# A change to a kernel

A Trainium2 kernel in raw Bass. Each change is traced through the code before it is run; then its result is given, and at the end why.

## The inputs

From the reference program:

~~~python
kernel_name = 'mk_adaln_d1_jaxref_r8_d3ca7a'
~~~

The reference program's inputs, by name, type and shape:

~~~text
L0_attn_x: float32 [4, 512, 128]
L0_attn_Wq: float32 [128, 128]
L0_attn_bq: float32 [128]
L0_attn_Wk: float32 [128, 128]
L0_attn_bk: float32 [128]
L0_attn_Wv: float32 [128, 128]
L0_attn_bv: float32 [128]
L0_ffn_gate_w: float32 [128, 8]
L0_ffn_gate_b: float32 [8]
L0_ffn_w1: float32 [8, 128, 256]
L0_ffn_b1: float32 [8, 256]
L0_ffn_w2: float32 [8, 128, 256]
L0_ffn_b2: float32 [8, 256]
L0_ffn_wg: float32 [8, 256, 256]
L0_ffn_bg: float32 [8, 256]
L0_ffn_w3: float32 [8, 256, 128]
L0_ffn_b3: float32 [8, 128]
L0_c: float32 [4, 128]
L0_wmod: float32 [128, 768]
~~~

## The kernel

This version passes the check below. Parts that the changes do not touch are left out, as marked.

~~~python
from contextlib import ExitStack
import concourse.bass as bass
from concourse import mybir
ALU = mybir.AluOpType
ACT = mybir.ActivationFunctionType
AX_X = mybir.AxisListType.X
F32 = mybir.dt.float32
F32R = mybir.dt.float32r
BF16 = mybir.dt.bfloat16
I32 = mybir.dt.int32
U32 = mybir.dt.uint32
P = 128
RING = 3
NEG = -1e30
EPS = 1e-5
def adaln_block(nc, x_in, wq_in, bq_in, wk_in, bk_in, wv_in, bv_in, gate_w_in, gate_b_in,
                w1_in, b1_in, w2_in, b2_in, wg_in, bg_in, w3_in, b3_in, c_in, wmod_in, out):
    B, T, D = x_in.shape
    E, _, F = w1_in.shape
    assert D == P and T % P == 0 and E == 8 and F == 2 * P
    J = T // P
    NB = B * J
    FC = F // P
    K2 = 2
    NR = NB * K2
    NT = (B * T * K2) // P + E - 1
    NT += -NT % RING
    NBIAS = 3 * F + D
    SCALE = 1.0 / float(D) ** 0.5
    SCORE_AT = [0, 512, 1024, 896]
    SCORES = 1280
    assert J == 4 and T == 512
    gate_rows = nc.dram_tensor("gate_rows", (B, 2, D), F32).ap()
    h2_rows = nc.dram_tensor("h2_rows", (B * T, D), F32).ap()
    y_rows = nc.dram_tensor("y_rows", (NR * P, D), F32).ap()
# ... lines 36 to 41 left out
    with ExitStack() as ctx:
        def sb(name, shape, dt=F32):
            return ctx.enter_context(nc.sbuf_tensor(name, shape, dt))
        def sem(name):
            return ctx.enter_context(nc.semaphore(name))
        psum = ctx.enter_context(nc.psum_tensor("psum", [P, 8, 512], F32))
        scores_ps = psum[:, 4:7, :].rearrange("p a n -> p (a n)")
        tiny = 320
# ... lines 50 to 52 left out
        before = sb("before", [P, P], BF16)
# ... lines 54 to 71 left out
        bqk = sb("bqk", [P, 2])
        bv_bc = sb("bv_bc", [P, P])
        gate_w = sb("gate_w", [P, E])
        gate_b = sb("gate_b", [P, E])
        raw = sb("raw", [P, NR * D])
        W12_HI, W12_LO, WG_HI, WG_LO = 0, 2 * F, 4 * F, (4 + FC) * F
        W3_AT = (4 + 2 * FC) * F
        BIAS_AT = W3_AT + FC * D
        REC = BIAS_AT + NBIAS
# ... lines 81 to 84 left out
        ga = sb("ga", [P, B, P])
# ... lines 86 to 88 left out
        mv = sb("mv", [P, 2, NB, 2])
        ln_v = sb("ln_v", [P, 2, NB])
        rs0 = sb("rs0", [P, 2, NB])
        newt_a = sb("newt_a", [P, 2, NB])
        newt_b = sb("newt_b", [P, 2, NB])
        rstd = sb("rstd", [P, 2, NB])
        nmr = sb("nmr", [P, 2, NB])
        norms = sb("norms", [P, 2, 2, J, P])
        xn, xn2 = norms[:, 0], norms[:, 1]
        ht = sb("ht", [P, T])
        ht_hi = sb("ht_hi", [P, T], F32R)
        ht_lo = sb("ht_lo", [P, T], F32R)
        qk_hi = sb("qk_hi", [P, 2, T], F32R)
        qk_lo = sb("qk_lo", [P, 2, T], F32R)
        v = sb("v", [P, 2, J, P])
        ex = sb("ex", [P, SCORES])
        mx = sb("mx", [P, 1])
        gmx = sb("gmx", [1, 1])
        nbias = sb("nbias", [P, 1])
        rowsum = sb("rowsum", [P, 1])
        rinv = sb("rinv", [P, 1])
        att = sb("att", [P, J, P])
        h2 = sb("h2", [P, 2, J, P])
        h2t = sb("h2t", [P, T])
        logits = sb("logits", [P, NB, E])
# ... lines 114 to 132 left out
        tile_f = sb("tile_f", [P, NR])
        lane_i = sb("lane_i", [P, NR], I32)
        lane_f = sb("lane_f", [P, NR])
        lane_hot = sb("lane_hot", [P, NR, P], BF16)
        tile_hot = ex[:, 0:NR * NT].rearrange("p (n t) -> p n t", t=NT)
        row_val = norms[:, :, :, :, :].rearrange("p a b j d -> p (a b j d)")[:, 0:NR * NT].bitcast(BF16) \
            .rearrange("p (n a t) -> p n a t", a=2, t=NT)
# ... lines 140 to 161 left out
        x_loaded = [sem(f"x_loaded{b}") for b in range(B)]
# ... lines 163 to 181 left out
        gates_loaded = sem("gates_loaded")
# ... lines 183 to 185 left out
        w_lo_ready = sem("w_lo_ready")
        var1_ready = sem("var1_ready")
        rs1_ready = sem("rs1_ready")
        norm1_step = sem("norm1_step")
        xn_ready = sem("xn_ready")
        xt_ps_ready = sem("xt_ps_ready")
        ht_ready = sem("ht_ready")
# ... lines 193 to 195 left out
        qk_hi_ready = sem("qk_hi_ready")
        qk_lo_ready = sem("qk_lo_ready")
        v_ps_ready = sem("v_ps_ready")
        v_ready = sem("v_ready")
        scores_ready = sem("scores_ready")
        mx_ready = sem("mx_ready")
        mx_t_ready = sem("mx_t_ready")
        gmx_ready = sem("gmx_ready")
        gmx_bc_ready = sem("gmx_bc_ready")
        nbias_ready = sem("nbias_ready")
        exp_done = sem("exp_done")
        pv_ready = sem("pv_ready")
        total_ready = sem("total_ready")
        rinv_ready = sem("rinv_ready")
        att_ready = sem("att_ready")
        x1_ready = sem("x1_ready")
        var2_ready = sem("var2_ready")
        rs2_ready = sem("rs2_ready")
        norm2_ready = sem("norm2_ready")
        xn2_ready = sem("xn2_ready")
        h2_ps_ready = sem("h2_ps_ready")
        h2_ready = sem("h2_ready")
        h2_stored = [sem(f"h2_stored{n}") for n in range(2)]
        x2t_ps_ready = sem("x2t_ps_ready")
        h2t_ready = sem("h2t_ready")
        logits_ps_ready = sem("logits_ps_ready")
        logits_ready = sem("logits_ready")
# ... lines 223 to 255 left out
        NCH = 4
        CH = E // NCH
        def weights(n):
            es = slice(n % NCH * CH, n % NCH * CH + CH)
            full = raw[:, :].rearrange("p (e n) -> p e n", e=E)[:, es]
            hi, lo = (W12_HI, W12_LO) if n < NCH else (WG_HI, WG_LO)
            return full, rec[:, es, hi:hi + 2 * F], rec[:, es, lo:lo + 2 * F]
# ... lines 263 to 315 left out
        def _(pool):
            steps = [0]
            def done(ins):
                steps[0] += 1
                ins.then_inc(const_step, 1)
                pool.wait_ge(const_step, steps[0])
# ... lines 322 to 339 left out
            nc.gpsimd.tensor_copy(kb_f[:], kb_i[:]).then_inc(iota_ready, 1)
            def weights_lo(n):
                pool.wait_ge(w12_loaded if n < NCH else wg_loaded, 32)
                pool.wait_ge(w_hi_ready, n + 1)
                full, hi, lo = weights(n)
                nc.gpsimd.tensor_tensor(lo, full, hi.bitcast(F32), ALU.subtract).then_inc(w_lo_ready, 1)
            rows = slice(J, NB)
            mv1, r0, na, nb_ = mv[:, 0, rows], rs0[:, 0, rows], newt_a[:, 0, rows], newt_b[:, 0, rows]
            step = nc.gpsimd
            pool.wait_ge(rs1_ready, 2)
            pool.wait_ge(var1_ready, 2)
            step.tensor_scalar(na, mv1[:, :, 1], EPS, None, ALU.add).then_inc(norm1_step, 1)
            pool.wait_ge(norm1_step, 1)
            step.tensor_tensor(nb_, na, r0, ALU.mult).then_inc(norm1_step, 1)
            pool.wait_ge(norm1_step, 2)
            step.tensor_tensor(na, nb_, r0, ALU.mult).then_inc(norm1_step, 1)
            pool.wait_ge(norm1_step, 3)
            step.tensor_scalar(nb_, na, -0.5, 1.5, ALU.mult, ALU.add).then_inc(norm1_step, 1)
            pool.wait_ge(norm1_step, 4)
            step.tensor_tensor(rstd[:, 0, rows], nb_, r0, ALU.mult).then_inc(norm1_step, 1)
            pool.wait_ge(norm1_step, 5)
            step.tensor_tensor(na, mv1[:, :, 0], rstd[:, 0, rows], ALU.mult).then_inc(norm1_step, 1)
            pool.wait_ge(norm1_step, 6)
            step.tensor_scalar(nmr[:, 0, rows], na, -1.0, None, ALU.mult).then_inc(norm1_step, 1)
            pool.wait_ge(norm1_step, 7)
            def normalise1(b):
                if b >= 2:
                    pool.wait_ge(xt_ps_ready, b - 1)
                for j in range(J):
                    n = b * J + j
                    ins = step.tensor_scalar(xn[:, b % 2, j], x[:, b, j], rstd[:, 0, n:n + 1], nmr[:, 0, n:n + 1],
                                             ALU.mult, ALU.add)
                ins.then_inc(xn_ready, 1)
            normalise1(1)
            normalise1(2)
            weights_lo(0)
            weights_lo(1)
            normalise1(3)
            for n in range(2, 2 * NCH):
                weights_lo(n)
            def gather(t):
                if t >= RING:
                    pool.wait_ge(m_xt_ps, t - RING + 1)
                nc.gpsimd.indirect_dma_start(
                    xg[:, t % RING], None, h2_rows,
                    bass.IndirectOffsetOnAxis(tok_i[:, t:t + 1].bitcast(U32), axis=0)).then_inc(gathered[t % RING], 16)
            def scatter(t):
                pool.wait_ge(m_y, t + 1)
                nc.gpsimd.indirect_dma_start(
                    y_rows, bass.IndirectOffsetOnAxis(row_i[:, t:t + 1].bitcast(U32), axis=0),
                    y[:, t % RING], None, bounds_check=NR * P - 1, oob_is_err=False).then_inc(scattered[t % RING], 16)
            pool.wait_ge(rows_idx_ready, 1)
            for n in range(2):
                pool.wait_ge(h2_stored[n], 16 * (B // 2))
            ahead = RING + 2
            for t in range(ahead):
# ... lines 396 to 401 left out
            def __init__(self, engine):
                self.engine = engine
                self.regs = [engine.alloc_register(f"rec_of_slot{r}") for r in range(RING)]
                self.held = {}
            def load(self, slot, t):
                self.engine.reg_load(self.regs[slot], te[0:1, bass.ds(t, 1)])
                self.held[slot] = self.engine.snap(self.regs[slot], min_val=0, max_val=(E - 1) * REC)
            def hold(self):
                for r in (2, 1, 0):
                    self.held[r] = self.engine.snap(self.regs[r], min_val=0, max_val=(E - 1) * REC)
            def cut(self, slot, at, n):
                return rec_all[:, bass.ds(self.held[slot] + at, n)]
        def pipeline(engine, step):
            last = NT // RING - 1
            step(-1, 1, True, True, False, False)
            step(-1, 2, True, True, True, False)
            for slot in range(RING):
                step(0, slot, True, True, True, True)
            with engine.Fori(1, last, 1) as turn:
                for slot in range(RING):
                    step(turn, slot, True, True, True, True)
            step(last, 0, True, False, True, True)
            step(last, 1, False, False, True, True)
            step(last, 2, False, False, False, True)
        @block.scalar
        def _(act):
            ac = nc.scalar.activation
            act.wait_ge(c_loaded, 16)
            ac(cs[:], c_sb[:], ACT.Silu).then_inc(silu_c_done, 1)
            nc.scalar.preload_act_table_set("natural_log_exp_and_others")
            lns = [0]
            def rsqrt_guess(layer, blocks, done):
                if lns[0] == 0:
                    act.wait_ge(consts_ready, 1)
                lns[0] += 1
                ac(ln_v[:, layer, blocks], mv[:, layer, blocks, 1], ACT.Ln, bias=eps_col[:, 0:1]).then_inc(act_step, 1)
                act.wait_ge(act_step, lns[0])
                ac(rs0[:, layer, blocks], ln_v[:, layer, blocks], ACT.Exp, scale=-0.5).then_inc(done, 1)
            def ht_take(b):
                act.wait_ge(xt_ps_ready, b + 1)
                if b == 0:
                    act.wait_ge(mod_ready, 1)
                else:
                    act.wait_ge(v_ps_ready, b)
                for h, done in ((ht_hi, ht_hi_ready), (ht, ht_ready)):
                    ac(h[:], psum[:, 0], ACT.Identity, bias=mod_t[:, 0, b:b + 1], scale=mod_t[:, 1, b:b + 1]) \
                        .then_inc(done, 1)
            def qk_round(b, n):
                act.wait_ge(qk_ps_ready, 2 * b + n + 1)
                if b == 0 and n == 0:
                    act.wait_ge(small_loaded, 80)
                if b >= 1 and n == 0:
                    act.wait_ge(scores_ready, b)
                ac(qk_hi[:, n], psum[:, 1 + n], ACT.Identity, bias=bqk[:, n:n + 1]).then_inc(qk_hi_ready, 1)
            def exps(b):
                act.wait_ge(nbias_ready, b + 1)
                if b >= 1:
                    act.wait_ge(total_ready, b)
                ac(ex[:], scores_ps[:, 0:SCORES], ACT.Exp, bias=nbias[:, 0:1], scale=SCALE,
                   accum_out=rowsum[:, 0:1]).then_inc(exp_done, 1)
            def weights_hi(n):
                act.wait_ge(w12_loaded if n < NCH else wg_loaded, 32)
                full, hi, _ = weights(n)
                ac(hi, full, ACT.Copy).then_inc(w_hi_ready, 1)
            def guess2(b):
                act.wait_ge(var2_ready, b + 1)
                rsqrt_guess(1, slice(b * J, b * J + J), rs2_ready)
            def normalise2(b):
                act.wait_ge(norm2_ready, b + 1)
                if b >= 2:
                    act.wait_ge(x2t_ps_ready, b - 1)
                for j in range(J):
                    n = b * J + j
                    ins = ac(xn2[:, b % 2, j], x[:, b, j], ACT.Identity, bias=nmr[:, 1, n:n + 1],
                             scale=rstd[:, 1, n:n + 1])
                ins.then_inc(xn2_ready, 1)
            def h2t_take(b):
                act.wait_ge(x2t_ps_ready, b + 1)
                ac(h2t[:], psum[:, 7], ACT.Identity, bias=mod_t[:, 2, b:b + 1], scale=mod_t[:, 3, b:b + 1]) \
                    .then_inc(h2t_ready, 1)
            def h2_take(b):
                act.wait_ge(h2_ps_ready, b + 1)
                if b >= 2:
                    act.wait_ge(h2_stored[b % 2], 16 * (b // 2))
                ac(h2[:, b % 2], psum[:, 0].rearrange("p (j d) -> p j d", j=J), ACT.Copy).then_inc(h2_ready, 1)
            act.wait_ge(var1_ready, 1)
            rsqrt_guess(0, slice(0, J), rs1_ready)
            act.wait_ge(var1_ready, 2)
            rsqrt_guess(0, slice(J, NB), rs1_ready)
            ht_take(0)
            qk_round(0, 0)
            qk_round(0, 1)
            weights_hi(0)
            weights_hi(1)
            for b in range(B):
                if b + 1 < B:
                    ht_take(b + 1)
                if b >= 1:
                    h2t_take(b - 1)
                if b + 1 < B:
                    qk_round(b + 1, 0)
                exps(b)
                if b + 1 < B:
                    qk_round(b + 1, 1)
                if b >= 1:
                    h2_take(b - 1)
                if b == 0:
                    weights_hi(2)
                    weights_hi(3)
                guess2(b)
                if b >= 2:
                    weights_hi(NCH + b - 2)
                normalise2(b)
            h2t_take(B - 1)
            h2_take(B - 1)
            weights_hi(NCH + 2)
            weights_hi(NCH + 3)
            act.wait_ge(gap_ready, 1)
            ac(gap_e[:], gap[:], ACT.Exp).then_inc(gap_e_ready, 1)
            nc.scalar.preload_act_table_set("silu_and_others")
            def xt_round(count):
                act.wait_ge(m_xt_ps, count)
                ac(xt_hi[:], psum[:, 0, 0:P], ACT.Copy).then_inc(m_xt_hi, 1)
            def step(turn, slot, up, nxt, mid, down):
                i = turn * RING + (slot + 2)
                if nxt:
                    xt_round(i + 2)
                if down:
                    act.wait_ge(m_st_ps, i - 1)
                    ac(st[:], psum[:, 4, 0:F], ACT.Copy).then_inc(m_st, 1)
                if up:
                    act.wait_ge(m_zt_ps, i + 1)
                    ac(zt_hi[:], psum[:, 2, 0:F], ACT.Copy).then_inc(m_zt_hi, 1)
                if mid:
                    act.wait_ge(m_gs, i)
                    ac(s[:], gs[:], ACT.Silu).then_inc(m_s, 1)
            xt_round(1)
            pipeline(act, step)
            for b in range(B):
                act.wait_ge(y_loaded[b], 16)
                for j in range(J):
                    n = b * J + j
# ... lines 544 to 546 left out
        def _(dve):
            vec = nc.vector
            steps = [0]
            def done(ins):
                steps[0] += 1
                ins.then_inc(dve_step, 1)
                dve.wait_ge(dve_step, steps[0])
            def over_j(t, b):
                return t[:, b].unsqueeze(1).to_broadcast([P, J, P])
            def variances(layer, blocks, done_sem):
                for n in blocks:
                    ins = vec.bn_stats(stats[:, layer, n], x[:, n // J, n % J])
                done(ins)
                for n in blocks:
                    ins = vec.bn_aggr(mv[:, layer, n], stats[:, layer, n])
                ins.then_inc(done_sem, 1)
            def refine(layer, b, rs_ready):
                ns = slice(b * J, b * J + J)
                r0, na, nb_ = rs0[:, layer, ns], newt_a[:, layer, ns], newt_b[:, layer, ns]
                dve.wait_ge(rs_ready, b + 1)
                done(vec.scalar_tensor_tensor(out=na, in0=mv[:, layer, ns, 1], scalar=EPS, in1=r0,
                                              op0=ALU.add, op1=ALU.mult))
                done(vec.scalar_tensor_tensor(out=nb_, in0=na, scalar=-0.5, in1=r0, op0=ALU.mult, op1=ALU.mult))
                done(vec.scalar_tensor_tensor(out=rstd[:, layer, ns], in0=nb_, scalar=1.5, in1=r0,
                                              op0=ALU.add, op1=ALU.mult))
                return vec.scalar_tensor_tensor(out=nmr[:, layer, ns], in0=mv[:, layer, ns, 0], scalar=-1.0,
                                                in1=rstd[:, layer, ns], op0=ALU.mult, op1=ALU.mult)
            def ht_rest(b):
                dve.wait_ge(ht_ready, b + 1)
                vec.tensor_tensor(ht_lo[:], ht[:], ht_hi[:].bitcast(F32), ALU.subtract).then_inc(ht_lo_ready, 1)
            def qkv_take(b):
                for n in range(2):
                    dve.wait_ge(qk_hi_ready, 2 * b + n + 1)
                    vec.scalar_tensor_tensor(out=qk_lo[:, n], in0=psum[:, 1 + n], scalar=bqk[:, n:n + 1],
                                             in1=qk_hi[:, n].bitcast(F32), op0=ALU.add, op1=ALU.subtract) \
                        .then_inc(qk_lo_ready, 1)
                dve.wait_ge(v_ps_ready, b + 1)
                if b >= 2:
                    dve.wait_ge(pv_ready, b - 1)
                vec.tensor_tensor(v[:, b % 2], psum[:, 3].rearrange("p (j d) -> p j d", j=J),
                                  bv_bc[:].unsqueeze(1).to_broadcast([P, J, P]), ALU.add).then_inc(v_ready, 1)
            def logits_take(b):
                dve.wait_ge(logits_ps_ready, b + 1)
                blocks = slice(b * J, b * J + J)
                vec.tensor_tensor(logits[:, blocks], psum[:, 1, 0:J * E].rearrange("p (j e) -> p j e", e=E),
                                  gate_b[:].unsqueeze(1).to_broadcast([P, J, E]), ALU.add).then_inc(logits_ready, 1)
                dve.wait_ge(logits_ready, b + 1)
                for n in range(b * J, b * J + J):
                    ins = vec.max(topv[:, n], logits[:, n])
                done(ins)
                for n in range(b * J, b * J + J):
                    ins = vec.max_index(topi[:, n], topv[:, n], logits[:, n])
                done(ins)
            dve.wait_ge(c_t_ps, 1)
            vec.tensor_copy(c_t[:], psum[:, 7, 0:B]).then_inc(c_t_ready, 1)
            dve.wait_ge(x_loaded[0], 16)
            variances(0, range(0, J), var1_ready)
            dve.wait_ge(var1_ready, 1)
            dve.wait_ge(mod_ps, 1)
            done(vec.tensor_copy(mod_t[:], psum[:, 3, 0:4 * B].rearrange("p (n b) -> p n b", b=B)))
# ... lines 607 to 611 left out
                ins = vec.tensor_scalar(xn[:, 0, j], x[:, 0, j], rstd[:, 0, j:j + 1], nmr[:, 0, j:j + 1],
                                        ALU.mult, ALU.add)
            ins.then_inc(xn_ready, 1)
            for b in range(1, B):
                dve.wait_ge(x_loaded[b], 16)
            variances(0, range(J, NB), var1_ready)
            dve.wait_ge(wqkv_loaded, 48)
            vec.tensor_copy(wqk_hi[:], wqk[:]).then_inc(wqk_hi_ready, 1)
            dve.wait_ge(wqk_hi_ready, 1)
            vec.tensor_tensor(wqk_lo[:], wqk[:], wqk_hi[:].bitcast(F32), ALU.subtract).then_inc(wqk_ready, 1)
            ht_rest(0)
            dve.wait_ge(gates_ps, 1)
# ... lines 624 to 628 left out
            vec.scalar_tensor_tensor(out=gates[:], in0=gate_sign[:], scalar=-1.0, in1=gates[:],
                                     op0=ALU.add, op1=ALU.mult).then_inc(gates_ready, 1)
            vec.memset(member[:, NB], 0.0)
            dve.wait_ge(small_loaded, 80)
            qkv_take(0)
            for b in range(B):
                dve.wait_ge(scores_ready, b + 1)
                vec.reduce_max(mx[:], scores_ps[:, 0:SCORES], AX_X).then_inc(mx_ready, 1)
                if b + 1 < B:
                    ht_rest(b + 1)
                dve.wait_ge(mx_t_ready, b + 1)
                vec.reduce_max(gmx[:], psum[0:1, 6, tiny:tiny + P], AX_X).then_inc(gmx_ready, 1)
                dve.wait_ge(gmx_bc_ready, b + 1)
                vec.tensor_scalar(nbias[:], psum[:, 6, tiny:tiny + 1], -SCALE, None, ALU.mult) \
                    .then_inc(nbias_ready, 1)
                if b + 1 < B:
                    qkv_take(b + 1)
                dve.wait_ge(total_ready, b + 1)
                vec.reciprocal(rinv[:], psum[:, 6, tiny:tiny + 1]).then_inc(rinv_ready, 1)
                dve.wait_ge(rinv_ready, b + 1)
                if b == 0:
                    dve.wait_ge(gates_loaded, 32)
                dve.wait_ge(pv_ready, b + 1)
                vec.scalar_tensor_tensor(out=att[:], in0=psum[:, 7].rearrange("p (j d) -> p j d", j=J),
                                         scalar=rinv[:, 0:1], in1=over_j(ga, b), op0=ALU.mult, op1=ALU.mult) \
                    .then_inc(att_ready, 1)
                dve.wait_ge(att_ready, b + 1)
                vec.tensor_tensor(x[:, b], att[:], x[:, b], ALU.add).then_inc(x1_ready, 1)
                dve.wait_ge(x1_ready, b + 1)
                variances(1, range(b * J, b * J + J), var2_ready)
                if b >= 1:
                    logits_take(b - 1)
                refine(1, b, rs2_ready).then_inc(norm2_ready, 1)
            logits_take(B - 1)
            done(vec.tensor_copy(topf[:], topi[:, :, 0:K2]))
            dve.wait_ge(iota_ready, 1)
            done(vec.tensor_tensor(chosen[:], iota_f[:, 0:E].unsqueeze(1).unsqueeze(1).to_broadcast([P, NB, K2, E]),
                                   topf[:].unsqueeze(3).to_broadcast([P, NB, K2, E]), ALU.is_equal))
            vec.tensor_tensor(member[:, 0:NB], chosen[:, :, 0], chosen[:, :, 1], ALU.add).then_inc(member_ready, 1)
            vec.tensor_tensor(gap[:], topv[:, :, 1], topv[:, :, 0], ALU.subtract).then_inc(gap_ready, 1)
            dve.wait_ge(ranks_ready, 1)
            ranks = psum[:, 7, 0:(NB + 1) * E].rearrange("p (n e) -> p n e", e=E)
# ... lines 671 to 685 left out
                                   tile_f[:].unsqueeze(2).to_broadcast([P, NR, NT]), ALU.is_equal))
            vec.tensor_scalar(row_val[:, :, 0], tile_hot, part_f[:, 0:1], None, ALU.mult)
            vec.tensor_tensor(row_val[:, :, 1], tile_hot, kb_f[:].unsqueeze(2).to_broadcast([P, NR, NT]), ALU.mult)
            for n in range(NR):
                ins = vec.tensor_scalar(lane_hot[:, n], iota_bf[:], lane_f[:, n:n + 1], None, ALU.is_equal)
            ins.then_inc(hot_ready, 1)
            done(vec.tensor_tensor(te_cmp, iota_f[0:1, 0:NT].unsqueeze(2).to_broadcast([1, NT, E]),
                                   tiles_to[0:1].unsqueeze(1).to_broadcast([1, NT, E]), ALU.is_ge))
            done(vec.tensor_reduce(te_f[:], te_cmp, AX_X, ALU.add))
            vec.tensor_scalar(te[:], te_f[:], float(E - 1), float(REC), ALU.min, ALU.mult).then_inc(te_ready, 1)
            dve.wait_ge(rows_ps_ready, 1)
            done(vec.tensor_copy(row_lo[:], psum[:, 6, 0:NT]))
# ... lines 698 to 708 left out
            def xt_rest(count):
                dve.wait_ge(m_xt_hi, count)
                vec.tensor_tensor(xt_lo[:], psum[:, 0, 0:P], xt_hi[:].bitcast(F32), ALU.subtract).then_inc(m_xt_lo, 1)
            def step(turn, slot, up, nxt, mid, down):
                i = turn * RING + (slot + 2)
                here, before_, before2 = (slot + 2) % RING, (slot + 1) % RING, slot
# ... lines 715 to 746 left out
            for b in range(B):
# ... lines 748 to 755 left out
                done(vec.tensor_tensor(att[:], att[:], over_j(gb, b), ALU.mult))
                vec.tensor_tensor(x[:, b], att[:], x[:, b], ALU.add).then_inc(out_ready, 1)
        @block.tensor
        def _(pe):
            mm = nc.tensor.matmul
            def split_product(acc, w_hi, w_lo, m_hi, m_lo, masked=False):
                mm(acc, w_hi, m_hi, start=True, stop=False)
                if masked:
                    mm(acc[:, 0:P], ident_bf[:], causal[:], start=False, stop=False, skip_group_check=True)
                mm(acc, w_hi, m_lo, start=False, stop=False)
                return mm(acc, w_lo, m_hi, start=False, stop=True)
# ... lines 767 to 776 left out
            ins.then_inc(gates_ps, 1)
            def turn_x(b):
                pe.wait_ge(xn_ready, b + 1)
                if b >= 3:
                    pe.wait_ge(h2_ready, b - 2)
                for j in range(J):
                    ins = nc.tensor.transpose(psum[:, 0, j * P:j * P + P], xn[:, b % 2, j], ident[:])
                ins.then_inc(xt_ps_ready, 1)
            def project_qk(b, n):
                if n == 0:
                    pe.wait_ge(ht_lo_ready, b + 1)
                    if b == 0:
                        pe.wait_ge(wqk_ready, 1)
                    else:
                        pe.wait_ge(qk_lo_ready, 2 * b)
                    if b >= 3:
                        pe.wait_ge(logits_ready, b - 2)
                split_product(psum[:, 1 + n], wqk_hi[:, n], wqk_lo[:, n], ht_hi[:], ht_lo[:]).then_inc(qk_ps_ready, 1)
            def project_v(b):
                if b == 0:
                    pe.wait_ge(mod_ready, 1)
                else:
                    pe.wait_ge(v_ready, b)
                for j in range(J):
                    ins = mm(psum[:, 3, j * P:j * P + P], ht[:, j * P:j * P + P], wv[:], start=True, stop=True)
                ins.then_inc(v_ps_ready, 1)
            def scores(b):
                pe.wait_ge(qk_lo_ready, 2 * b + 2)
                if b == 0:
                    pe.wait_ge(gates_ready, 1)
                else:
                    pe.wait_ge(exp_done, b)
                    pe.wait_ge(rinv_ready, b)
                for i in range(J):
                    n = T - i * P
                    acc = scores_ps[:, SCORE_AT[i]:SCORE_AT[i] + n]
                    ks, qs = slice(i * P, i * P + P), slice(i * P, T)
                    ins = split_product(acc, qk_hi[:, 1, ks], qk_lo[:, 1, ks], qk_hi[:, 0, qs], qk_lo[:, 0, qs],
                                        masked=True)
                ins.then_inc(scores_ready, 1)
            def turn_max(b):
                pe.wait_ge(mx_ready, b + 1)
                nc.tensor.transpose(psum[0:1, 6, tiny:tiny + P], mx[:], ident[:]).then_inc(mx_t_ready, 1)
            def spread_max(b):
                pe.wait_ge(gmx_ready, b + 1)
                mm(psum[:, 6, tiny:tiny + 1], ones[0:1, :], gmx[:], start=True, stop=True).then_inc(gmx_bc_ready, 1)
            def values(b):
                pe.wait_ge(exp_done, b + 1)
                mm(psum[:, 6, tiny:tiny + 1], ones[:], rowsum[:], start=True, stop=True).then_inc(total_ready, 1)
                pe.wait_ge(v_ready, b + 1)
                if b >= 1:
                    pe.wait_ge(h2t_ready, b)
                for j in range(J):
                    for i in range(j + 1):
                        at = SCORE_AT[i] + (j - i) * P
                        ins = mm(psum[:, 7, j * P:j * P + P], ex[:, at:at + P], v[:, b % 2, i],
                                 start=(i == 0), stop=(i == j))
                ins.then_inc(pv_ready, 1)
            def turn_x2(b):
                pe.wait_ge(xn2_ready, b + 1)
                for j in range(J):
                    ins = nc.tensor.transpose(psum[:, 7, j * P:j * P + P], xn2[:, b % 2, j], ident[:])
                ins.then_inc(x2t_ps_ready, 1)
            def gate(b):
                pe.wait_ge(h2t_ready, b + 1)
                pe.wait_ge(qk_lo_ready, 2 * min(b + 2, B - 1) + 1)
                if b >= 1:
                    pe.wait_ge(logits_ready, b)
                for j in range(J):
                    ins = mm(psum[:, 1, j * E:j * E + E], h2t[:, j * P:j * P + P], gate_w[:], start=True, stop=True)
                ins.then_inc(logits_ps_ready, 1)
            def turn_h2(b):
                pe.wait_ge(h2t_ready, b + 1)
                pe.wait_ge(ht_ready, min(b + 3, B))
                if b >= 1:
                    pe.wait_ge(h2_ready, b)
                for j in range(J):
                    ins = nc.tensor.transpose(psum[:, 0, j * P:j * P + P], h2t[:, j * P:j * P + P], ident[:])
                ins.then_inc(h2_ps_ready, 1)
            turn_x(0)
            project_qk(0, 0)
            project_qk(0, 1)
            project_v(0)
            for b in range(B):
                scores(b)
                if b + 1 < B:
                    turn_x(b + 1)
                if b >= 1:
                    turn_x2(b - 1)
                turn_max(b)
                if b + 1 < B:
                    project_qk(b + 1, 0)
                spread_max(b)
                if b + 1 < B:
                    project_qk(b + 1, 1)
                if b >= 1:
                    turn_h2(b - 1)
                if b + 1 < B:
                    project_v(b + 1)
                values(b)
                if b >= 1:
                    gate(b - 1)
            turn_x2(B - 1)
            gate(B - 1)
            turn_h2(B - 1)
            pe.wait_ge(member_ready, 1)
            pe.wait_ge(att_ready, B)
            ranks = psum[:, 7, 0:(NB + 1) * E]
            mm(ranks, before[:], member[:].rearrange("p n e -> p (n e)"), start=True, stop=False)
            for n in range(NB):
                mm(ranks[:, (n + 1) * E:], ones_bf[:],
                         member[:, n].unsqueeze(1).to_broadcast([P, NB - n, E]), start=False, stop=False,
                         skip_group_check=True)
            mm(ranks, ones_bf[:], member[:, NB].unsqueeze(1).to_broadcast([P, NB + 1, E]), start=False, stop=True).then_inc(ranks_ready, 1)
            pe.wait_ge(hot_ready, 1)
            for n in range(NR):
# ... lines 893 to 895 left out
            def turn_rows(slot, count, arrived):
                pe.wait_ge(gathered[slot], arrived)
                nc.tensor.transpose(psum[:, 0, 0:P], xg[:, slot], ident[:]).then_inc(m_xt_ps, 1)
            def step(turn, slot, up, nxt, mid, down):
                i = turn * RING + (slot + 2)
                here, before_, before2 = (slot + 2) % RING, (slot + 1) % RING, slot
# ... lines 902 to 949 left out
_INS = ['L0_attn_x', 'L0_attn_Wq', 'L0_attn_bq', 'L0_attn_Wk', 'L0_attn_bk', 'L0_attn_Wv', 'L0_attn_bv',
        'L0_ffn_gate_w', 'L0_ffn_gate_b', 'L0_ffn_w1', 'L0_ffn_b1', 'L0_ffn_w2', 'L0_ffn_b2', 'L0_ffn_wg',
        'L0_ffn_bg', 'L0_ffn_w3', 'L0_ffn_b3', 'L0_c', 'L0_wmod']
_OUTS = [((4, 512, 128), 'float32')]
def kernel(**inputs):
# ... lines 955 to 960 left out
    for name in _INS:
        a = _np.ascontiguousarray(inputs[name])
        arrays[f"in_{name}_dram"] = a
        args.append(nc.dram_tensor(f"in_{name}_dram", a.shape, _mybir.dt.from_np(a.dtype), kind="ExternalInput").ap())
    for i, (shape, dtype) in enumerate(_OUTS):
        dt = _mybir.dt.from_np(_np.dtype(dtype))
        args.append(nc.dram_tensor(f"out_{i}_dram", shape, dt, kind="ExternalOutput").ap())
# ... lines 968 to 972 left out
~~~

## The check

Each version is built for the chip and then run in the instruction-level simulator with its race detector on. The run must end, and the outputs must be finite and agree with the reference within bounds. A version can fail by a data race, a semaphore race, a deadlock, NaN or inf, wrong values, a read of memory that it has not written, or a refusal by the build. The simulator fills memory that was never written with NaN and refuses most reads of bytes that still belong to an earlier tile.

## Change 1, to the kernel above

~~~diff
--- before.py
+++ after.py
@@ -98,8 +98,8 @@
         ht = sb("ht", [P, T])
         ht_hi = sb("ht_hi", [P, T], F32R)
         ht_lo = sb("ht_lo", [P, T], F32R)
-        qk_hi = sb("qk_hi", [P, 2, T], F32R)
-        qk_lo = sb("qk_lo", [P, 2, T], F32R)
+        qk_hi = sb("qk_hi", [P, 2, 2, T], F32R)
+        qk_lo = sb("qk_lo", [P, 2, 2, T], F32R)
         v = sb("v", [P, 2, J, P])
         ex = sb("ex", [P, SCORES])
         mx = sb("mx", [P, 1])
@@ -133,7 +133,7 @@
         tile_f = sb("tile_f", [P, NR])
         lane_i = sb("lane_i", [P, NR], I32)
         lane_f = sb("lane_f", [P, NR])
-        lane_hot = sb("lane_hot", [P, NR, P], BF16)
+        lane_hot = raw[:, 0:NR * P // 2].bitcast(BF16).rearrange("p (n q) -> p n q", q=P)
         tile_hot = ex[:, 0:NR * NT].rearrange("p (n t) -> p n t", t=NT)
         row_val = norms[:, :, :, :, :].rearrange("p a b j d -> p (a b j d)")[:, 0:NR * NT].bitcast(BF16) \
             .rearrange("p (n a t) -> p n a t", a=2, t=NT)
@@ -343,25 +343,24 @@
                 pool.wait_ge(w_hi_ready, n + 1)
                 full, hi, lo = weights(n)
                 nc.gpsimd.tensor_tensor(lo, full, hi.bitcast(F32), ALU.subtract).then_inc(w_lo_ready, 1)
-            rows = slice(J, NB)
-            mv1, r0, na, nb_ = mv[:, 0, rows], rs0[:, 0, rows], newt_a[:, 0, rows], newt_b[:, 0, rows]
             step = nc.gpsimd
-            pool.wait_ge(rs1_ready, 2)
-            pool.wait_ge(var1_ready, 2)
-            step.tensor_scalar(na, mv1[:, :, 1], EPS, None, ALU.add).then_inc(norm1_step, 1)
-            pool.wait_ge(norm1_step, 1)
-            step.tensor_tensor(nb_, na, r0, ALU.mult).then_inc(norm1_step, 1)
-            pool.wait_ge(norm1_step, 2)
-            step.tensor_tensor(na, nb_, r0, ALU.mult).then_inc(norm1_step, 1)
-            pool.wait_ge(norm1_step, 3)
-            step.tensor_scalar(nb_, na, -0.5, 1.5, ALU.mult, ALU.add).then_inc(norm1_step, 1)
-            pool.wait_ge(norm1_step, 4)
-            step.tensor_tensor(rstd[:, 0, rows], nb_, r0, ALU.mult).then_inc(norm1_step, 1)
-            pool.wait_ge(norm1_step, 5)
-            step.tensor_tensor(na, mv1[:, :, 0], rstd[:, 0, rows], ALU.mult).then_inc(norm1_step, 1)
-            pool.wait_ge(norm1_step, 6)
-            step.tensor_scalar(nmr[:, 0, rows], na, -1.0, None, ALU.mult).then_inc(norm1_step, 1)
-            pool.wait_ge(norm1_step, 7)
+            counts = [0]
+            def refine1(first, last, ready):
+                rows = slice(first * J, last * J)
+                mv1, r0, na, nb_ = mv[:, 0, rows], rs0[:, 0, rows], newt_a[:, 0, rows], newt_b[:, 0, rows]
+                def then(ins):
+                    counts[0] += 1
+                    ins.then_inc(norm1_step, 1)
+                    pool.wait_ge(norm1_step, counts[0])
+                pool.wait_ge(var1_ready, ready)
+                pool.wait_ge(rs1_ready, ready)
+                then(step.tensor_scalar(na, mv1[:, :, 1], EPS, None, ALU.add))
+                then(step.tensor_tensor(nb_, na, r0, ALU.mult))
+                then(step.tensor_tensor(na, nb_, r0, ALU.mult))
+                then(step.tensor_scalar(nb_, na, -0.5, 1.5, ALU.mult, ALU.add))
+                then(step.tensor_tensor(rstd[:, 0, rows], nb_, r0, ALU.mult))
+                then(step.tensor_tensor(na, mv1[:, :, 0], rstd[:, 0, rows], ALU.mult))
+                then(step.tensor_scalar(nmr[:, 0, rows], na, -1.0, None, ALU.mult))
             def normalise1(b):
                 if b >= 2:
                     pool.wait_ge(xt_ps_ready, b - 1)
@@ -370,12 +369,12 @@
                     ins = step.tensor_scalar(xn[:, b % 2, j], x[:, b, j], rstd[:, 0, n:n + 1], nmr[:, 0, n:n + 1],
                                              ALU.mult, ALU.add)
                 ins.then_inc(xn_ready, 1)
+            refine1(1, 2, 2)
             normalise1(1)
+            refine1(2, B, 3)
             normalise1(2)
-            weights_lo(0)
-            weights_lo(1)
             normalise1(3)
-            for n in range(2, 2 * NCH):
+            for n in range(2 * NCH):
                 weights_lo(n)
             def gather(t):
                 if t >= RING:
@@ -450,9 +449,9 @@
                 act.wait_ge(qk_ps_ready, 2 * b + n + 1)
                 if b == 0 and n == 0:
                     act.wait_ge(small_loaded, 80)
-                if b >= 1 and n == 0:
-                    act.wait_ge(scores_ready, b)
-                ac(qk_hi[:, n], psum[:, 1 + n], ACT.Identity, bias=bqk[:, n:n + 1]).then_inc(qk_hi_ready, 1)
+                if b >= 2 and n == 0:
+                    act.wait_ge(scores_ready, b - 1)
+                ac(qk_hi[:, b % 2, n], psum[:, 1 + n], ACT.Identity, bias=bqk[:, n:n + 1]).then_inc(qk_hi_ready, 1)
             def exps(b):
                 act.wait_ge(nbias_ready, b + 1)
                 if b >= 1:
@@ -484,38 +483,38 @@
                 if b >= 2:
                     act.wait_ge(h2_stored[b % 2], 16 * (b // 2))
                 ac(h2[:, b % 2], psum[:, 0].rearrange("p (j d) -> p j d", j=J), ACT.Copy).then_inc(h2_ready, 1)
-            act.wait_ge(var1_ready, 1)
-            rsqrt_guess(0, slice(0, J), rs1_ready)
-            act.wait_ge(var1_ready, 2)
-            rsqrt_guess(0, slice(J, NB), rs1_ready)
+            def guess1(first, last, ready):
+                act.wait_ge(var1_ready, ready)
+                rsqrt_guess(0, slice(first * J, last * J), rs1_ready)
+            guess1(0, 1, 1)
+            guess1(1, 2, 2)
             ht_take(0)
+            guess1(2, B, 3)
             qk_round(0, 0)
             qk_round(0, 1)
-            weights_hi(0)
-            weights_hi(1)
-            for b in range(B):
-                if b + 1 < B:
-                    ht_take(b + 1)
-                if b >= 1:
-                    h2t_take(b - 1)
-                if b + 1 < B:
-                    qk_round(b + 1, 0)
-                exps(b)
-                if b + 1 < B:
-                    qk_round(b + 1, 1)
-                if b >= 1:
-                    h2_take(b - 1)
+            ht_take(1)
+            for b in range(B + 2):
+                if 1 <= b <= B:
+                    guess2(b - 1)
+                if b + 2 < B:
+                    ht_take(b + 2)
+                if b >= 2:
+                    h2t_take(b - 2)
                 if b == 0:
-                    weights_hi(2)
-                    weights_hi(3)
-                guess2(b)
+                    qk_round(1, 0)
+                    qk_round(1, 1)
+                if b < B:
+                    exps(b)
+                if b + 2 < B:
+                    qk_round(b + 2, 0)
+                    qk_round(b + 2, 1)
+                if 1 <= b <= B:
+                    normalise2(b - 1)
                 if b >= 2:
-                    weights_hi(NCH + b - 2)
-                normalise2(b)
-            h2t_take(B - 1)
-            h2_take(B - 1)
-            weights_hi(NCH + 2)
-            weights_hi(NCH + 3)
+                    h2_take(b - 2)
+                if b < NCH:
+                    weights_hi(2 * b)
+                    weights_hi(2 * b + 1)
             act.wait_ge(gap_ready, 1)
             ac(gap_e[:], gap[:], ACT.Exp).then_inc(gap_e_ready, 1)
             nc.scalar.preload_act_table_set("silu_and_others")
@@ -574,12 +573,13 @@
             def ht_rest(b):
                 dve.wait_ge(ht_ready, b + 1)
                 vec.tensor_tensor(ht_lo[:], ht[:], ht_hi[:].bitcast(F32), ALU.subtract).then_inc(ht_lo_ready, 1)
-            def qkv_take(b):
+            def qk_rest(b):
                 for n in range(2):
                     dve.wait_ge(qk_hi_ready, 2 * b + n + 1)
-                    vec.scalar_tensor_tensor(out=qk_lo[:, n], in0=psum[:, 1 + n], scalar=bqk[:, n:n + 1],
-                                             in1=qk_hi[:, n].bitcast(F32), op0=ALU.add, op1=ALU.subtract) \
+                    vec.scalar_tensor_tensor(out=qk_lo[:, b % 2, n], in0=psum[:, 1 + n], scalar=bqk[:, n:n + 1],
+                                             in1=qk_hi[:, b % 2, n].bitcast(F32), op0=ALU.add, op1=ALU.subtract) \
                         .then_inc(qk_lo_ready, 1)
+            def v_take(b):
                 dve.wait_ge(v_ps_ready, b + 1)
                 if b >= 2:
                     dve.wait_ge(pv_ready, b - 1)
@@ -588,7 +588,7 @@
             def logits_take(b):
                 dve.wait_ge(logits_ps_ready, b + 1)
                 blocks = slice(b * J, b * J + J)
-                vec.tensor_tensor(logits[:, blocks], psum[:, 1, 0:J * E].rearrange("p (j e) -> p j e", e=E),
+                vec.tensor_tensor(logits[:, blocks], psum[:, 7, 0:J * E].rearrange("p (j e) -> p j e", e=E),
                                   gate_b[:].unsqueeze(1).to_broadcast([P, J, E]), ALU.add).then_inc(logits_ready, 1)
                 dve.wait_ge(logits_ready, b + 1)
                 for n in range(b * J, b * J + J):
@@ -612,9 +612,8 @@
                 ins = vec.tensor_scalar(xn[:, 0, j], x[:, 0, j], rstd[:, 0, j:j + 1], nmr[:, 0, j:j + 1],
                                         ALU.mult, ALU.add)
             ins.then_inc(xn_ready, 1)
-            for b in range(1, B):
-                dve.wait_ge(x_loaded[b], 16)
-            variances(0, range(J, NB), var1_ready)
+            dve.wait_ge(x_loaded[1], 16)
+            variances(0, range(J, 2 * J), var1_ready)
             dve.wait_ge(wqkv_loaded, 48)
             vec.tensor_copy(wqk_hi[:], wqk[:]).then_inc(wqk_hi_ready, 1)
             dve.wait_ge(wqk_hi_ready, 1)
@@ -629,37 +628,50 @@
             vec.scalar_tensor_tensor(out=gates[:], in0=gate_sign[:], scalar=-1.0, in1=gates[:],
                                      op0=ALU.add, op1=ALU.mult).then_inc(gates_ready, 1)
             vec.memset(member[:, NB], 0.0)
+            for b in range(2, B):
+                dve.wait_ge(x_loaded[b], 16)
+            variances(0, range(2 * J, NB), var1_ready)
             dve.wait_ge(small_loaded, 80)
-            qkv_take(0)
-            for b in range(B):
-                dve.wait_ge(scores_ready, b + 1)
-                vec.reduce_max(mx[:], scores_ps[:, 0:SCORES], AX_X).then_inc(mx_ready, 1)
-                if b + 1 < B:
-                    ht_rest(b + 1)
-                dve.wait_ge(mx_t_ready, b + 1)
-                vec.reduce_max(gmx[:], psum[0:1, 6, tiny:tiny + P], AX_X).then_inc(gmx_ready, 1)
-                dve.wait_ge(gmx_bc_ready, b + 1)
-                vec.tensor_scalar(nbias[:], psum[:, 6, tiny:tiny + 1], -SCALE, None, ALU.mult) \
-                    .then_inc(nbias_ready, 1)
-                if b + 1 < B:
-                    qkv_take(b + 1)
-                dve.wait_ge(total_ready, b + 1)
-                vec.reciprocal(rinv[:], psum[:, 6, tiny:tiny + 1]).then_inc(rinv_ready, 1)
-                dve.wait_ge(rinv_ready, b + 1)
+            qk_rest(0)
+            v_take(0)
+            ht_rest(1)
+            for b in range(B + 2):
+                if b < B:
+                    dve.wait_ge(scores_ready, b + 1)
+                    vec.reduce_max(mx[:], scores_ps[:, 0:SCORES], AX_X).then_inc(mx_ready, 1)
+                if 1 <= b <= B:
+                    refine(1, b - 1, rs2_ready).then_inc(norm2_ready, 1)
+                if b < B:
+                    dve.wait_ge(mx_t_ready, b + 1)
+                    vec.reduce_max(gmx[:], psum[0:1, 6, tiny:tiny + P], AX_X).then_inc(gmx_ready, 1)
+                    dve.wait_ge(gmx_bc_ready, b + 1)
+                    vec.tensor_scalar(nbias[:], psum[:, 6, tiny:tiny + 1], -SCALE, None, ALU.mult) \
+                        .then_inc(nbias_ready, 1)
                 if b == 0:
-                    dve.wait_ge(gates_loaded, 32)
-                dve.wait_ge(pv_ready, b + 1)
-                vec.scalar_tensor_tensor(out=att[:], in0=psum[:, 7].rearrange("p (j d) -> p j d", j=J),
-                                         scalar=rinv[:, 0:1], in1=over_j(ga, b), op0=ALU.mult, op1=ALU.mult) \
-                    .then_inc(att_ready, 1)
-                dve.wait_ge(att_ready, b + 1)
-                vec.tensor_tensor(x[:, b], att[:], x[:, b], ALU.add).then_inc(x1_ready, 1)
-                dve.wait_ge(x1_ready, b + 1)
-                variances(1, range(b * J, b * J + J), var2_ready)
-                if b >= 1:
-                    logits_take(b - 1)
-                refine(1, b, rs2_ready).then_inc(norm2_ready, 1)
-            logits_take(B - 1)
+                    qk_rest(1)
+                    v_take(1)
+                if b + 2 < B:
+                    ht_rest(b + 2)
+                if 2 <= b < B + 2:
+                    logits_take(b - 2)
+                if b + 2 < B:
+                    qk_rest(b + 2)
+                if b < B:
+                    dve.wait_ge(total_ready, b + 1)
+                    vec.reciprocal(rinv[:], psum[:, 6, tiny:tiny + 1]).then_inc(rinv_ready, 1)
+                    dve.wait_ge(rinv_ready, b + 1)
+                    if b == 0:
+                        dve.wait_ge(gates_loaded, 32)
+                    dve.wait_ge(pv_ready, b + 1)
+                    vec.scalar_tensor_tensor(out=att[:], in0=psum[:, 7].rearrange("p (j d) -> p j d", j=J),
+                                             scalar=rinv[:, 0:1], in1=over_j(ga, b), op0=ALU.mult, op1=ALU.mult) \
+                        .then_inc(att_ready, 1)
+                    dve.wait_ge(att_ready, b + 1)
+                    vec.tensor_tensor(x[:, b], att[:], x[:, b], ALU.add).then_inc(x1_ready, 1)
+                    dve.wait_ge(x1_ready, b + 1)
+                    variances(1, range(b * J, b * J + J), var2_ready)
+                if b + 2 < B:
+                    v_take(b + 2)
             done(vec.tensor_copy(topf[:], topi[:, :, 0:K2]))
             dve.wait_ge(iota_ready, 1)
             done(vec.tensor_tensor(chosen[:], iota_f[:, 0:E].unsqueeze(1).unsqueeze(1).to_broadcast([P, NB, K2, E]),
@@ -686,6 +698,7 @@
                                    tile_f[:].unsqueeze(2).to_broadcast([P, NR, NT]), ALU.is_equal))
             vec.tensor_scalar(row_val[:, :, 0], tile_hot, part_f[:, 0:1], None, ALU.mult)
             vec.tensor_tensor(row_val[:, :, 1], tile_hot, kb_f[:].unsqueeze(2).to_broadcast([P, NR, NT]), ALU.mult)
+            dve.wait_ge(w_lo_ready, 2 * NCH)
             for n in range(NR):
                 ins = vec.tensor_scalar(lane_hot[:, n], iota_bf[:], lane_f[:, n:n + 1], None, ALU.is_equal)
             ins.then_inc(hot_ready, 1)
@@ -777,8 +790,6 @@
             ins.then_inc(gates_ps, 1)
             def turn_x(b):
                 pe.wait_ge(xn_ready, b + 1)
-                if b >= 3:
-                    pe.wait_ge(h2_ready, b - 2)
                 for j in range(J):
                     ins = nc.tensor.transpose(psum[:, 0, j * P:j * P + P], xn[:, b % 2, j], ident[:])
                 ins.then_inc(xt_ps_ready, 1)
@@ -789,8 +800,6 @@
                         pe.wait_ge(wqk_ready, 1)
                     else:
                         pe.wait_ge(qk_lo_ready, 2 * b)
-                    if b >= 3:
-                        pe.wait_ge(logits_ready, b - 2)
                 split_product(psum[:, 1 + n], wqk_hi[:, n], wqk_lo[:, n], ht_hi[:], ht_lo[:]).then_inc(qk_ps_ready, 1)
             def project_v(b):
                 if b == 0:
@@ -811,7 +820,8 @@
                     n = T - i * P
                     acc = scores_ps[:, SCORE_AT[i]:SCORE_AT[i] + n]
                     ks, qs = slice(i * P, i * P + P), slice(i * P, T)
-                    ins = split_product(acc, qk_hi[:, 1, ks], qk_lo[:, 1, ks], qk_hi[:, 0, qs], qk_lo[:, 0, qs],
+                    hi, lo = qk_hi[:, b % 2], qk_lo[:, b % 2]
+                    ins = split_product(acc, hi[:, 1, ks], lo[:, 1, ks], hi[:, 0, qs], lo[:, 0, qs],
                                         masked=True)
                 ins.then_inc(scores_ready, 1)
             def turn_max(b):
@@ -825,7 +835,9 @@
                 mm(psum[:, 6, tiny:tiny + 1], ones[:], rowsum[:], start=True, stop=True).then_inc(total_ready, 1)
                 pe.wait_ge(v_ready, b + 1)
                 if b >= 1:
-                    pe.wait_ge(h2t_ready, b)
+                    pe.wait_ge(att_ready, b)
+                if b >= 2:
+                    pe.wait_ge(logits_ready, b - 1)
                 for j in range(J):
                     for i in range(j + 1):
                         at = SCORE_AT[i] + (j - i) * P
@@ -834,20 +846,20 @@
                 ins.then_inc(pv_ready, 1)
             def turn_x2(b):
                 pe.wait_ge(xn2_ready, b + 1)
+                pe.wait_ge(att_ready, min(b + 2, B))
+                if b >= 1:
+                    pe.wait_ge(logits_ready, b)
                 for j in range(J):
                     ins = nc.tensor.transpose(psum[:, 7, j * P:j * P + P], xn2[:, b % 2, j], ident[:])
                 ins.then_inc(x2t_ps_ready, 1)
             def gate(b):
                 pe.wait_ge(h2t_ready, b + 1)
-                pe.wait_ge(qk_lo_ready, 2 * min(b + 2, B - 1) + 1)
-                if b >= 1:
-                    pe.wait_ge(logits_ready, b)
                 for j in range(J):
-                    ins = mm(psum[:, 1, j * E:j * E + E], h2t[:, j * P:j * P + P], gate_w[:], start=True, stop=True)
+                    ins = mm(psum[:, 7, j * E:j * E + E], h2t[:, j * P:j * P + P], gate_w[:], start=True, stop=True)
                 ins.then_inc(logits_ps_ready, 1)
             def turn_h2(b):
                 pe.wait_ge(h2t_ready, b + 1)
-                pe.wait_ge(ht_ready, min(b + 3, B))
+                pe.wait_ge(ht_ready, min(b + 5, B))
                 if b >= 1:
                     pe.wait_ge(h2_ready, b)
                 for j in range(J):
@@ -857,28 +869,31 @@
             project_qk(0, 0)
             project_qk(0, 1)
             project_v(0)
-            for b in range(B):
-                scores(b)
-                if b + 1 < B:
-                    turn_x(b + 1)
-                if b >= 1:
-                    turn_x2(b - 1)
-                turn_max(b)
-                if b + 1 < B:
-                    project_qk(b + 1, 0)
-                spread_max(b)
-                if b + 1 < B:
-                    project_qk(b + 1, 1)
-                if b >= 1:
-                    turn_h2(b - 1)
-                if b + 1 < B:
-                    project_v(b + 1)
-                values(b)
-                if b >= 1:
-                    gate(b - 1)
-            turn_x2(B - 1)
-            gate(B - 1)
-            turn_h2(B - 1)
+            turn_x(1)
+            for b in range(B + 2):
+                if b < B:
+                    scores(b)
+                if b == 0:
+                    project_qk(1, 0)
+                    project_qk(1, 1)
+                    project_v(1)
+                if b + 2 < B:
+                    turn_x(b + 2)
+                if b >= 2:
+                    turn_x2(b - 2)
+                if b < B:
+                    turn_max(b)
+                    spread_max(b)
+                if b >= 2:
+                    gate(b - 2)
+                if b + 2 < B:
+                    project_qk(b + 2, 0)
+                    project_qk(b + 2, 1)
+                    project_v(b + 2)
+                if b < B:
+                    values(b)
+                if b >= 2:
+                    turn_h2(b - 2)
             pe.wait_ge(member_ready, 1)
             pe.wait_ge(att_ready, B)
             ranks = psum[:, 7, 0:(NB + 1) * E]
~~~

### Trace

1. Hunks in order.
 - `qk_hi`, `qk_lo` gain a slot dimension.
 - `lane_hot` becomes a bf16 view of `raw`.
 - Pool: layer-1 refinement split into `refine1(1,2,2)` and `refine1(2,B,3)`; all `weights_lo` moved behind `normalise1(3)`.
 - ACT: `qk_round` writes slot `b % 2` and waits `scores_ready` b-1 from b=2; three `guess1` calls; loop over B+2 trips.
 - DVE: `qkv_take` split in `qk_rest` and `v_take`; logits read from bank 7; variances in three parts; loop over B+2; wait `w_lo_ready` 8 before `lane_hot`.
 - PE: waits removed from `turn_x`, `project_qk`, `gate`; added to `values`, `turn_x2`; `gate` writes bank 7; `turn_h2` waits `ht_ready` min(b+5,B); new loop order.

2. Space. B=4, J=4, NR=32. Each qk tensor grows by 2·512·4 = 4096 bytes, together 8192. The old `lane_hot` held 32·128·2 = 8192 bytes. Net zero. The view takes 2048 of the 4096 floats of `raw`, giving 4096 bf16, shape [P,32,128]. Legal.

3. Is `raw` free when `lane_hot` is written? Its readers are `weights_hi(n)` on ACT and `weights_lo(n)` on Pool; `weights_lo(n)` waits `w_hi_ready` n+1 and its load semaphore. `dve.wait_ge(w_lo_ready, 2 * NCH)` therefore orders all 16 reads and the loads they saw. `y_loaded` hints at a later load, perhaps into `raw`; its lines are left out. Any load of scattered rows follows `scattered`, Pool's `rows_idx_ready`, DVE's `rows_ps_ready`, and the PE matmuls that read `lane_hot`. Other views of `raw` may be among left-out lines; nothing printed shows one.

4. Prologue semaphores. `var1_ready` now goes 1, 2, 3. `rs1_ready` goes 1, 2, 3 from the three guesses, `lns` giving `act_step` 1, 2, 3. Pool's `refine1(1,2,2)` covers columns 4:8, the next 8:16; `counts` runs 1..14 on `norm1_step` and every dependent Pool op waits. Can Pool's `xn_ready` increment meet the PE wait for 1 before DVE's own? Pool first waits `var1_ready` 2, which DVE raises after its block-0 `xn_ready` increment. Closed.

5. Can the prologue lock? ACT: guess(0), guess(1), `ht_take(0)`, guess(2..3), `qk_round(0,*)`, `ht_take(1)`. Guess 2 needs `var1_ready` 3, which DVE reaches after `ht_rest(0)` and the gates, and `ht_rest(0)` needs only `ht_take(0)`, ahead of that guess. DVE's `ht_rest(1)` needs `ht_take(1)`, needing `turn_x(1)` and `project_v(0)`; PE issues both before `scores(0)`. `xn_ready` 2 comes from Pool without a cycle. The gates' inner lines are partly left out.

6. Bank 0. `turn_x(1)` overwrites what `ht_take(0)` reads: `project_qk(0,0)` already waited `ht_lo_ready` 1, raised after `ht_ready` 1, the second ACT read. `turn_x(2)` follows `project_qk(1,0)` with `ht_lo_ready` 2, `turn_x(3)` follows 3. `turn_h2(0)` waits `ht_ready` min(5,4)=4, and no `turn_x` follows, so the removed `h2_ready` wait is not needed. Later `turn_h2(b)` waits `h2_ready` b.

7. `ht`, `ht_hi`, `ht_lo` single. `ht_take(b)` waits `v_ps_ready` b. PE completes matmuls in program order, as the Trainium skill's TensorE page states, so the earlier projection is done with them; `ht_rest(b)` comes after. Closed.

8. Banks 1, 2 and qk slots. `project_qk(b,0)` waits `qk_lo_ready` 2b: both DVE reads, hence both ACT reads, of b-1 are over. Slot reuse: `qk_round(2)` waits `scores_ready` 1, `qk_round(3)` waits 2; `qk_rest` comes behind `qk_hi_ready` 5..8. Logits no longer touch bank 1, so the removed `logits_ready` wait closes too. `scores(b)` waits `qk_lo_ready` 2b+2 and reads slot b%2.

9. Trip b=0 for deadlock. PE: scores(0), qk(1), v(1), x(2), max, spread, qk(2), v(2), values(0). ACT: ht(2), qk(1), exps(0), qk(2), weights 0-1. DVE: max, gmx, nbias, qk_rest(1), v_take(1), ht_rest(2), qk_rest(2), total, att, var2, v_take(2). qk(1) on PE needs `ht_lo` 2, `qk_lo` 2: prologue. ht(2) needs `v_ps_ready` 2 and `xt_ps_ready` 3, both before `turn_max(0)`. qk(2) on PE needs `ht_lo` 3 and `qk_lo` 4; DVE supplies both after nbias, with ACT's qk(1) ahead of exps(0). `values(0)` needs `exp_done` 1, `v_ready` 1. Ends.

10. Trip b=1. DVE's `refine(1,0)` sits after `reduce_max`, before gmx; it needs `guess2(0)`, ACT's first item, after `var2_ready` 1 from trip 0. `turn_x(3)` precedes max; ht(3) then exps(1). `project_v(3)` needs `v_ready` 3, given at DVE trip 0's end. `values(1)` needs `att_ready` 1. `v_take(2)` and `v_take(3)` wait `pv_ready` 1 and 2, matching the v slots.

11. Trip b=2. `turn_x2(0)` needs `xn2_ready` 1 (ACT trip 1), `att_ready` 2 (DVE trip 1). `gate(0)` needs h2t_take(0), before exps(2). DVE does nbias, then `logits_take(0)`, then waits total; `values(2)` needs `exp_done` 3, `logits_ready` 1. ACT's `normalise2(1)` needs `norm2_ready` 2, given before gmx; `h2_take(0)` needs `turn_h2(0)` after values(2). No cycle. Trip 3 repeats with att 3, logits 2, `h2_ready` 1.

12. Trips 4, 5. `turn_x2(2)` needs `xn2_ready` 3 (ACT trip 3), att 4, logits 2. ACT `guess2(3)` needs `var2_ready` 4, DVE trip 3; DVE refines 3, ACT normalises it. `turn_x2(3)` needs `xn2_ready` 4, logits 3. Every block 0..3 is processed once on each engine.

13. Bank 7 overlaps. Writers in PE order from values(0) on: values(0), values(1), x2(0), gate(0), values(2), x2(1), gate(1), values(3), x2(2), gate(2), x2(3), gate(3), ranks. Guards: att 1; att 2; `h2t_ready` 1; logits 1; att 3; h2t 2; logits 2; att 4; h2t 3; logits 3; h2t 4; `member_ready`. Each covers the preceding reader. No accumulation group stays open across another `start=True`, so `has_written` clearing does no harm.

14. Other buffers. `h2t` is rewritten after `x2t_ps_ready` b+1, issued after `turn_h2(b-1)`. `ex` is rewritten behind `nbias_ready`, whose chain starts at scores(b), after values(b-1) on PE. Bank 6 tiny columns: scores(b) waits `rinv_ready` b. xn2 slot 0 for b=2 waits `x2t_ps_ready` 1. `row_val` over `norms` comes after logits 4, hence after x2(3).

15. Weights. `weights_hi(4)` now runs in trip 2 and waits `wg_loaded`; that load may need `w_lo_ready` 4, and Pool gets `w_hi_ready` 4 at ACT trip 1. The issuing queue's order is left out; no printed line makes it cyclic.

16. Weighing. No fault was found. The riskiest new access is `lane_hot` in `raw`, closed by `dve.wait_ge(w_lo_ready, 2 * NCH)`; next is bank 7 sharing, closed by `pe.wait_ge(att_ready, min(b + 2, B))` and the logits waits. What remains is in left-out lines. The forecast is a pass.

Verdict before the run: it passes the check (chance of passing: 88 in 100).

### Result

The version passed the check.

## Why change 1 passed

A near version deadlocked:

~~~text
DeadlockException: Deadlock detected!
simulate(): machine quiescent with 26 timeline(s) still parked — deadlock:
  core 0 I-1667: parked on SemWait { wait: SyncWait { sync_type: semaphore, id: 160, ant_name: Some("h2_ready"), wait_mode: sem_ge_imm, wait_value: Some(1), wait_reg: None }, receive_overhead_ns: 29 }
  core 0 I-188: parked on SemWait { wait: SyncWait { sync_type: semaphore, id: 128, ant_name: Some("w_hi_ready"), wait_mode: sem_ge_imm, wait_value: Some(3), wait_reg: None }, receive_overhead_ns: 35 }
[cut]
~~~

From that version to this one:

~~~diff
--- before.py
+++ after.py
@@ -791,6 +791,4 @@
             def turn_x(b):
                 pe.wait_ge(xn_ready, b + 1)
-                if b >= 3:
-                    pe.wait_ge(h2_ready, b - 2)
                 for j in range(J):
                     ins = nc.tensor.transpose(psum[:, 0, j * P:j * P + P], xn[:, b % 2, j], ident[:])
~~~

The place where the near version broke is PE's reordered bank 0 traffic. `turn_x(3)` now runs in trip 1 (`turn_x(b + 2)`), while `turn_h2(0)` runs in trip 2, at the end. The near version kept `pe.wait_ge(h2_ready, b - 2)` in `turn_x`, which for b=3 asks for `h2_ready` 1. That increment comes from ACT's `h2_take(0)`, which waits `h2_ps_ready` 1 from `turn_h2(0)`, an instruction later on PE's own in-order stream. PE would wait for itself.

The message fits this: I-1667 parked on `h2_ready` 1 is likely PE's `turn_x(3)`, though a waiter in the left-out lines, such as the store of h2, could wait for the same value. I-188 parked on `w_hi_ready` 3 is likely Pool's `weights_lo(2)`. It is a victim: ACT cannot pass `ht_take(3)`, which needs `xt_ps_ready` 4, so `weights_hi(2)` in trip 1 never runs. The message names no engine and is cut.

Removing the wait is also safe for the data. All four `turn_x` precede `turn_h2(0)` on PE, so no `turn_x` overwrites an h2 transpose. In the other direction `pe.wait_ge(ht_ready, min(b + 5, B))` asks for 4, so ACT has read the last `turn_x` result. The deciding rule, that a stream cannot wait on its own later instruction, comes from the code's order and agrees with the message.

On a chip. No chip run of this version is shown, and a pass in the simulator leaves that open.

The trace in hindsight. The forecast was right. Step 6 decided it: it placed `turn_h2(0)` behind all `turn_x` and found the removed `h2_ready` wait not needed. Steps 9 to 12 then found no cycle. Neither step said that keeping the wait would lock PE at `turn_x(3)`. Steps 3, 5 and 15 rested partly on left-out lines (later uses of `raw`, the gates, the order of the weight loads); the pass settles these for the simulator's check only.

To carry over. When a software pipeline is deepened so that a producer moves earlier on its engine, check every wait it carries: one whose increment depends on a later instruction of the same engine deadlocks, and it may be dropped only if the new order and the remaining waits protect the shared bank both ways, or the bank is no longer shared.
